# A change to a kernel

A Trainium2 kernel in raw Bass. Each change is traced through the code before it is run; then its result is given, and at the end why.

## The inputs

From the reference program:

~~~python
kernel_name = 'mk_prb_d1_jaxref_r8_8cc22e'
~~~

The reference program's inputs, by name, type and shape:

~~~text
L0_attn_x: float32 [32, 256, 128]
L0_attn_Wq: float32 [128, 128]
L0_attn_Wk: float32 [128, 128]
L0_attn_Wv: float32 [128, 256]
L0_attn_Wg: float32 [128, 256]
L0_attn_Wgk: float32 [128, 4]
L0_attn_bgk: float32 [4]
L0_attn_Wo: float32 [256, 128]
L0_attn_gnorm_w: float32 [64]
L0_ffn_gate_w: float32 [128, 8]
L0_ffn_w1: float32 [8, 128, 512]
L0_ffn_b1: float32 [8, 512]
L0_ffn_w2: float32 [8, 512, 128]
L0_ffn_b2: float32 [8, 128]
~~~

## The kernel

This version passes the check below. Parts that the changes do not touch are left out, as marked.

~~~python
from contextlib import ExitStack
import concourse.bass as bass
from concourse import mybir
ALU = mybir.AluOpType
ACT = mybir.ActivationFunctionType
AX = mybir.AxisListType
F32 = mybir.dt.float32
BF16 = mybir.dt.bfloat16
I32 = mybir.dt.int32
F32R = mybir.dt.float32r
P = 128
LN_EPS = 1e-5
RMS_EPS = 1e-5
# ... lines 14 to 30 left out
def build_layer(nc, x, Wq, Wk, Wv, Wg, Wgk, bgk, Wo, gnorm_w, gate_w, w1, b1, w2, b2, out):
    SEQS, SEQ, D = x.shape
    TOKENS = SEQS * SEQ
    TILES = TOKENS // P
    H = Wgk.shape[1]
    DK = Wq.shape[1] // H
    DV = Wv.shape[1] // H
    HV = H * DV
# ... lines 39 to 53 left out
    XW = D + 4
# ... lines 55 to 67 left out
    with ExitStack() as ctx:
# ... lines 69 to 74 left out
        ident = sb("ident", [P, P])
# ... lines 76 to 80 left out
        before = sb("before", [P, P], BF16)
# ... lines 82 to 90 left out
        neg_half = sb("neg_half", [P, 8])
# ... lines 92 to 101 left out
        wo_sb = sb("wo_sb", [P, 2, D])
# ... lines 103 to 108 left out
        x_all = sb("x_all", [P, TILES, XW])
# ... lines 110 to 114 left out
        vpe = sb("vpe", [P, TILES])
# ... lines 116 to 132 left out
        val = sb("val", [P, TILES, EXP])
        vmax = sb("vmax", [P, TILES])
        onehot = sb("onehot", [P, TILES, EXP], BF16)
# ... lines 136 to 142 left out
        slot_f = sb("slot_f", [P, TILES, EXP])
        pos = sb("pos", [P, TILES])
        pos_i = sb("pos_i", [P, TILES], I32)
# ... lines 146 to 149 left out
        x_hi = [sb(f"x_hi{j}", [P, SEQ], F32R) for j in range(2)]
        x_lo = [sb(f"x_lo{j}", [P, SEQ], F32R) for j in range(2)]
        gcB = [sb(f"gcB{j}", [P, 2 * H, P]) for j in range(2)]
        E = [sb(f"E{j}", [P, 2, H * P]) for j in range(2)]
        qb = sb("qb", [P, 2, SEQ])
        eqB = [sb(f"eqB{j}", [P, P]) for j in range(2)]
        qe = [sb(f"qe{j}", [P, P]) for j in range(2)]
        qk_sb = sb("qk_sb", [P, 2 * SEQ])
        kT = qk_sb[:, SEQ:2 * SEQ]
        v_sb = [sb(f"v_sb{j}", [P, 2, HV]) for j in range(2)]
        th = sb("th", [P, 2, HV])
        gate = [sb(f"gate{j}", [P, 2, HV]) for j in range(2)]
        kd = sb("kd", [P, H * DK])
        S_sb = sb("S_sb", [P, HV])
        pr = sb("pr", [P, 2, H * P])
        sq = sb("sq", [P, 2, HV])
        ms = [sb(f"ms{j}", [P, 2 * H]) for j in range(2)]
        msn = [sb(f"msn{j}", [P, 2 * H]) for j in range(2)]
        rms = [sb(f"rms{j}", [P, 2 * H]) for j in range(2)]
        og = sb("og", [P, 2, HV])
        on = sb("on", [P, 2, HV])
        oT = sb("oT", [P, 4, P])
        res = [sb(f"res{j}", [P, 2, D]) for j in range(2)]
        sidx = [sb(f"sidx{j}", [P, 1], I32) for j in range(R)]
        xg = [sb(f"xg{j}", [P, XW]) for j in range(R)]
        xgn = [sb(f"xgn{j}", [P, D]) for j in range(4)]
        xgT = [sb(f"xgT{j}", [P, P]) for j in range(2)]
        wbuf = [t[:].rearrange("p k n -> p (k n)")[:, 0:WB] for t in (gcB[0], gcB[1], E[0], E[1])]
        hid = [t[:].rearrange("p k (c n) -> p (k c) n", n=P) for t in (v_sb[0], th)]
        yb = [sb(f"yb{j}", [P, D]) for j in range(2)]
        yw = [sb(f"yw{j}", [P, D]) for j in range(R)]
        psQK = ps("psQK", [P, 512])
        psVG = ps("psVG", [P, 2, 512])
        psKS = ps("psKS", [P, 512])
        psA = ps("psA", [P, 2, 512])
        psO = ps("psO", [P, 512])
# ... lines 186 to 191 stand in the diff
        proj_loaded = sem("proj_loaded")
        w_loaded = sem("w_loaded")
        gc_stored = [sem(f"gc_stored{a}") for a in range(2)]
        eq_stored = [sem(f"eq_stored{a}") for a in range(2)]
        eqB_loaded = [sem(f"eqB_loaded{j}") for j in range(2)]
        gcB_loaded = [sem(f"gcB_loaded{j}") for j in range(2)]
        res_stored = [sem(f"res_stored{j}") for j in range(2)]
# ... lines 199 to 244 left out
        o_ready = sem("o_ready")
        q0_taken = sem("q0_taken")
        qe_ready = sem("qe_ready")
        oT_ps_ready = sem("oT_ps_ready")
        wo_ready = sem("wo_ready")
# ... lines 250 to 252 left out
        sq_ready = sem("sq_ready")
        e_ready = sem("e_ready")
        oT_copied = sem("oT_copied")
        dve_ms = sem("dve_ms")
        p_ready = sem("p_ready")
        kd_ready = sem("kd_ready")
        og_ready = sem("og_ready")
        dve_on = sem("dve_on")
        s_copied = sem("s_copied")
        gate_ready = sem("gate_ready")
        res_ready = sem("res_ready")
        e_masked = sem("e_masked")
        rms_ready = sem("rms_ready")
# ... lines 266 to 279 left out
        MS_N, Y_N = 2, 2
        LAST = SEQS - 1
# ... lines 282 to 286 left out
        def _(sp):
            def load_x(g):
                sp.dma_start(x_all[:, g * GT:(g + 1) * GT, 0:D], x_t[:, g * GT:(g + 1) * GT, :]).then_inc(x_loaded[g], 16)
# ... lines 290 to 292 left out
            for a in range(2):
                sp.dma_start(gn_col[a * DV:(a + 1) * DV, :], gnorm_w.rearrange("(d a) -> d a", a=1)).then_inc(small_loaded, 16)
# ... lines 295 to 310 left out
            def load_gc(i, j):
                s = i * 2 + j
                sp.dma_start(gcB[j][:].rearrange("p h t -> p (h t)"),
                             gc_dram[bass.ds(s * 2 * H, 2 * H), :].rearrange("r t -> (r t)").partition_broadcast(P)).then_inc(gcB_loaded[j], 16)
            def load_eq(i, j):
                s = i * 2 + j
                sp.dma_start(eqB[j][:], eq_dram[bass.ds((s * 2 + 1) * H, H), :].unsqueeze(1).to_broadcast([H, DK, P])).then_inc(eqB_loaded[j], 16)
            def store_res(i, j):
                s = i * 2 + j
                sp.wait_ge(res_ready, s + 1)
                sp.dma_start(out_t[:, bass.ds(s * 2, 2), :], res[j][:]).then_inc(res_stored[j], 16)
# ... lines 322 to 326 left out
            def step(i, j):
                s = i * 2 + j
                if inside(i, j, 2, SEQS):
                    sp.wait_ge(qe_ready, s + 1)
                    load_eq(i + 1, j)
                if inside(i, j, -3, SEQS):
                    store_res(*turn(i, j, -3, 2))
                if inside(i, j, 2, SEQS):
                    sp.wait_ge(e_ready, s + 1)
                    load_gc(i + 1, j)
# ... lines 337 to 361 left out
            sp.wait_ge(hi_ready, EXP * FC * D // SEQ)
            sp.wait_ge(lo_ready, EXP * FC * D // SEQ)
# ... lines 364 to 377 left out
            sp.wait_ge(placed, TILES * 16)
# ... lines 379 to 389 left out
            for j in range(2):
                sp.wait_ge(res_stored[j], SEQS // 2 * 16)
        @block.gpsimd
        def _(pool):
# ... lines 394 to 397 left out
            nc.gpsimd.memset(neg_half[:], -0.5).then_inc(first_consts, 1)
            nc.gpsimd.memset(ident[:], 1.0).then_inc(first_consts, 1)
# ... lines 400 to 402 left out
            nc.gpsimd.memset(centre[:], 1.0 - 1.0 / D).then_inc(first_consts, 1)
            pool.wait_ge(first_consts, 4)
            nc.gpsimd.affine_select(out=centre[:], in_=centre[:], pattern=[[1, P]], compare_op=ALU.is_equal,
                                    fill=-1.0 / D, base=0, channel_multiplier=-1).then_inc(first_consts, 1)
# ... lines 407 to 410 left out
            nc.gpsimd.memset(blank[:, :, D + 1:D + 2], float(TOKENS)).then_inc(blank_made, 1)
# ... lines 412 to 443 left out
            nc.gpsimd.tensor_copy(x_all[:, :, D + 1], ids[:]).then_inc(rows_made, 1)
            pool.wait_ge(proj_loaded, 4 * 16)
            nc.gpsimd.tensor_scalar(wq_sb[:], wq_sb[:], float(DK) ** -0.5, None, ALU.mult).then_inc(wq_scaled, 1)
# ... lines 447 to 450 left out
            def mask_dec(i, j):
# ... lines 452 to 454 left out
                nc.gpsimd.affine_select(out=E[j][:], in_=E[j][:], pattern=[[0, 2 * H], [1, P]], compare_op=ALU.is_ge,
                                        fill=0.0, base=0, channel_multiplier=-1).then_inc(e_masked, 1)
            def rms_step(i, j):
                s = i * 2 + j
                pool.wait_ge(dve_ms, (s + 1) * MS_N)
                nc.gpsimd.tensor_tensor(rms[j][:], msn[j][:], neg_half[:, 0:2 * H], ALU.pow).then_inc(rms_ready, 1)
            def row_terms():
                pool.wait_ge(dve_stats, 2 * STATS_N)
                pool.wait_ge(rstd_ready, 2)
                nc.gpsimd.tensor_scalar(neg_mean[:], msum[:], -0.5, None, ALU.mult).then_inc(rows_made, 1)
                pool.wait_ge(rows_made, 2)
                nc.gpsimd.tensor_tensor(x_all[:, :, D + 3], neg_mean[:], rstd[:], ALU.mult).then_inc(rows_made, 1)
            def scale_logits():
                pool.wait_ge(dve_route, ROUTE["onehot"])
                nc.gpsimd.tensor_tensor(d_all[:], d_all[:], rstd[:].unsqueeze(2).to_broadcast([P, TILES, EXP]), ALU.mult).then_inc(logits_scaled, 1)
            def place_rows(t):
                pool.sem_inc(tick, 1)
                nc.gpsimd.indirect_dma_start(out=sorted_dram, out_offset=bass.IndirectOffsetOnAxis(ap=pos_i[:, t:t + 1], axis=0),
                                             in_=x_all[:, t, :], in_offset=None).then_inc(placed, 16)
            def step(s):
                t = placed_by(s - 1)
                n = placed_by(s) - t
                if s == 0:
                    mask_dec(0, 0)
                    row_terms()
                if s >= 1:
                    if 2 <= s < SEQS:
                        pool.wait_ge(dve_on, s - 1)
                    if s == 1:
                        scale_logits()
                    rms_step(*divmod(s - 1, 2))
                if s == 2:
                    finish_band()
                if s == PLACE_FROM:
                    pool.wait_ge(dve_late, LATE)
                    pool.wait_ge(rows_made, 3)
                    pool.wait_ge(sort_cleared, CLEARS * 16)
                if n:
                    place_rows(t)
                if n == 3:
                    place_rows(t + 1)
                if s + 1 < SEQS:
                    if s >= 2:
                        pool.wait_ge(dve_on, s)
# ... lines 499 to 505 stand in the diff
                nc.gpsimd.tensor_copy(wbuf[b], w1b[:, bass.ds(e, 1), :].rearrange("p a n -> p (a n)")).then_inc(first_w, 1)
            for s in range(SEQS - 1):
                step(s)
            pool.wait_ge(dve_late, LATE + 3)
            pool.wait_ge(w_loaded, W_LOADS * 16)
# ... lines 511 to 517 stand in the diff
                b = i * R + j
                pool.wait_ge(dve_y, (b + 1) * Y_N)
                pool.wait_ge(sidx_ready, b + 1)
                nc.gpsimd.indirect_dma_start(out=out_rows, out_offset=bass.IndirectOffsetOnAxis(ap=sidx[j][:], axis=0),
                                             in_=yw[j][:], in_offset=None, bounds_check=TOKENS - 1, oob_is_err=False,
                                             compute_op=ALU.add).then_inc(scattered[j], 16)
            for j in range(2):
                pool.wait_ge(res_stored[j], SEQS // 2 * 16)
# ... lines 526 to 535 left out
        def _(pe):
            def transpose_x(g):
# ... lines 538 to 540 left out
                for k in range(GT):
                    last = nc.tensor.transpose(psA[:, g % 2, k * P:(k + 1) * P], x_all[:, g * GT + k, 0:D], ident[:])
# ... lines 543 to 552 left out
            ps_lgT = [psO, psKS, psO, psO]
# ... lines 554 to 589 left out
            def transpose_b1():
                pe.wait_ge(small_loaded, SMALL * 16)
                pe.wait_ge(lg_copied, 2)
                nc.tensor.transpose(psT[:, 3 * P:3 * P + EXP * FC], b1_rows[:], ident[0:EXP * FC, 0:EXP * FC]).then_inc(b1_ps_ready, 1)
# ... lines 594 to 608 left out
            def slots():
                pe.wait_ge(p_ready, (SLOTS_AT + 1) * 2)
# ... lines 611 to 619 left out
            def proj_qk(i, j):
# ... lines 621 to 624 left out
                if not (isinstance(i, int) and s == 0):
# ... lines 626 to 628 left out
                    else:
                        pe.wait_ge(qe_ready, s)
# ... lines 631 to 634 left out
            def proj_vg(i, j):
                s = i * 2 + j
                parts = [(x_hi[j], w_hi), (x_hi[j], w_lo), (x_lo[j], w_hi)]
                if not (isinstance(i, int) and s == 0):
# ... lines 639 to 641 left out
                    if not (isinstance(i, int) and s - 1 in BY_HALVES):
                        pe.wait_ge(p_ready, (s - 1) * 2 + 1)
# ... lines 644 to 647 left out
            def first_keys(i, j):
                s = i * 2 + j
                pe.wait_ge(qk_copied, s + 1)
                nc.tensor.transpose(psKS[:, 0:P], kT[:, 0:P], ident[:]).then_inc(k0_ready, 1)
            def scores(i, j):
                s = i * 2 + j
                pe.wait_ge(p_ready, s * 2)
# ... lines 655 to 664 left out
            def scores_by_halves(i, j):
                s = i * 2 + j
                if not (isinstance(i, int) and s == 0):
                    pe.wait_ge(p_ready, s * 2)
                for k in range(2):
                    for r in range(2):
                        rows_r = slice(r * 2 * DK, (r + 1) * 2 * DK)
                        last = nc.tensor.matmul(psA[:, r, k * SEQ:(k + 1) * SEQ].rearrange("p (b t) -> p b t", b=2), kT[rows_r, k * P:(k + 1) * P], qb[rows_r, :, k * P:(k + 1) * P],
# ... lines 673 to 675 left out
            def state(i, j):
# ... lines 677 to 679 left out
                for c in range(2):
                    last = nc.tensor.matmul(psKS[c * 2 * DK:(c + 1) * 2 * DK, HV:HV + 2 * DV], kd[:, c * 2 * DK:(c + 1) * 2 * DK],
                                            v_sb[j][:, 0, c * 2 * DV:(c + 1) * 2 * DV], start=True, stop=True)
                last.then_inc(s_ready, 1)
            def own_half(i, j, k):
                s = i * 2 + j
                if k == 0:
                    pe.wait_ge(p_ready, (s + 1) * 2)
                for h in range(H):
                    for c in range(2):
                        t = k * SEQ + h % 2 * P + c * P // 2
                        nc.tensor.matmul(psO[c * P // 2:(c + 1) * P // 2, k * HV + h * DV:k * HV + (h + 1) * DV], pr[:, h // 2, t:t + P // 2],
                                         v_sb[j][:, k, h * DV:(h + 1) * DV], start=(k == 0 and h == 0), stop=False,
                                         skip_group_check=True)
            def outputs(i, j):
                s = i * 2 + j
                if not (isinstance(i, int) and s == 0):
                    pe.wait_ge(og_ready, s)
                own_half(i, j, 0)
                own_half(i, j, 1)
                pe.wait_ge(s_copied, s + 1)
                pe.wait_ge(qe_ready, s + 1)
                for c in range(2):
                    last = nc.tensor.matmul(psO[c * P // 2:(c + 1) * P // 2, HV:2 * HV], qe[j][:, c * P // 2:(c + 1) * P // 2], S_sb[:],
                                            start=False, stop=(c == 1), skip_group_check=True)
                last.then_inc(o_ready, 1)
            def transpose_on(i, j):
                s = i * 2 + j
                pe.wait_ge(dve_on, (s + 1))
                if not (isinstance(i, int) and s == 0):
                    pe.wait_ge(res_ready, s)
                for k in range(2):
# ... lines 712 to 723 stand in the diff
                for k in range(2):
                    for a in range(2):
                        last = nc.tensor.matmul(psT[:, k * D:(k + 1) * D], oT[:, 2 * k + a, :], wo_sb[:, a, :],
                                                start=(a == 0), stop=(a == 1))
                last.then_inc(wo_ready, 1)
            def step(i, j, extra=None, ahead_of_outputs=None):
                first_keys(i, j)
                proj_qk(*turn(i, j, 1, 2))
                scores(i, j)
                project_out(*turn(i, j, -2, 2))
                if extra:
                    extra()
                proj_vg(*turn(i, j, 1, 2))
                state(i, j)
                if ahead_of_outputs:
                    ahead_of_outputs()
                outputs(i, j)
                transpose_on(*turn(i, j, -1, 2))
            xT_flat = xT_all[:].rearrange("p s n -> p (s n)")
            pe.wait_ge(first_consts, 3)
            for a in range(8):
                nc.tensor.matmul(psT[:, 0:P], ident[:], ident[:], start=True, stop=True)
# ... lines 746 to 805 left out
            step(2, 0, extra=block_ends, ahead_of_outputs=slots)
            step(2, 1)
            with pe.Fori(3, SEQS // 2 - 1) as i:
                for j in range(2):
                    step(i, j)
            last = SEQS // 2 - 1
            step(last, 0)
            psXT = [psQK, psKS]
            psY = [psA[:, 0, :], psA[:, 1, :]]
            def transpose_rows(i, j):
# ... lines 816 to 819 left out
                nc.tensor.transpose(psXT[j % 2][:, 0:P], xgn[j % 4][:], ident[:]).then_inc(xgT_ps_ready, 1)
# ... lines 821 to 833 left out
            def layer2(i, j, e):
                b = i * R + j
                pe.wait_ge(gelu_done, b + 1)
                if isinstance(i, int) and b < 2:
                    pe.wait_ge(p_ready, SEQS * 2)
                else:
                    pe.wait_ge(dve_y, (b - 2) * Y_N + 1)
                for c in range(FC):
                    last = nc.tensor.matmul(psY[j % 2][:, 0:D], hid[j % 2][:, c, :],
# ... lines 843 to 845 left out
            def expert_of(b):
                return pe.value_load(be[0:1, bass.ds(b, 1)], min_val=0, max_val=EXP - 1)
            def block_step(i, j):
                layer1(i, j)
                e = expert_of(i * R + j - 1)
                if not (isinstance(i, int) and i * R + j + 1 >= BLOCKS):
                    transpose_rows(*turn(i, j, 1, R))
                layer2(*turn(i, j, -1, R), e)
            pe.wait_ge(dve_late, LATE + 3)
            pe.wait_ge(w_loaded, W_LOADS * 16)
            first_keys(last, 1)
            scores_by_halves(last, 1)
            pe.wait_ge(qe_ready, SEQS)
# ... lines 859 to 879 stand in the diff
                block_step(0, j)
            for i in range(1, TURNS - 1):
                for j in range(R):
                    block_step(i, j)
            for j in range(TAIL):
                block_step(TURNS - 1, j)
            layer2(TURNS - 1, TAIL - 1, expert_of(BLOCKS - 1))
        @block.scalar
        def _(act):
# ... lines 889 to 892 left out
            act.dma_start(wvg_sb[:, 0:HV], Wv).then_inc(proj_loaded, 16)
            act.dma_start(wvg_sb[:, HV:2 * HV], Wg).then_inc(proj_loaded, 16)
            act.preload_act_table_set("natural_log_exp_and_others")
            xT_flat = xT_all[:].rearrange("p s n -> p (s n)")
            def copy_xT(g):
                act.wait_ge(xt_ps_ready, g + 1)
                nc.scalar.copy(xT_flat[:, g * GT * P:(g + 1) * GT * P], psA[:, g % 2, :]).then_inc(xT_copied, 1)
            def pad_wr():
                act.wait_ge(wr_centred, 1)
                act.wait_ge(first_consts, 6)
                nc.scalar.copy(wr_pad[:, 0:NL], psVG[:, 1, 0:NL]).then_inc(wr_padded, 1)
            def w_high():
                act.wait_ge(w_centred, 1)
                nc.scalar.copy(w_hi[:, 0:2 * P], psQK[:, 0:2 * P]).then_inc(w_hi_ready, 1)
                nc.scalar.copy(w_hi[:, 2 * P:2 * P + HV], psVG[:, 0, 0:HV]).then_inc(w_hi_ready, 1)
                nc.scalar.activation(w_hi[:, 2 * P + HV:], psVG[:, 0, HV:2 * HV], ACT.Copy, scale=0.5).then_inc(w_hi_ready, 1)
            ps_lgT = [psO, psKS, psO, psO]
            def copy_lgT(S):
# ... lines 911 to 913 left out
                nc.scalar.copy(lgT[S % 2], ps_lgT[S][:]).then_inc(lgT_copied, 1)
            def copy_lg(S):
                act.wait_ge(lg_ps_ready, S + 1)
                n = GT * GT
                nc.scalar.copy(lg[:, S * n:(S + 1) * n, :].rearrange("p (g k) n -> p g k n", k=GT),
                               psT[:].rearrange("p (k g n) -> p g k n", g=GT, n=LS)[:, :, :, 0:NL]).then_inc(lg_copied, 1)
            def log_var(a):
                act.wait_ge(dve_stats, (a + 1) * STATS_N)
                nc.scalar.activation(lnv[:], vpe[:, a * HT:(a + 1) * HT].unsqueeze(2).to_broadcast([P, HT, H]), ACT.Ln).then_inc(act_decay, 1)
# ... lines 923 to 930 left out
            def decay_rows(a):
                act.wait_ge(pe_decay, [1, 4][a])
                nc.scalar.copy(gcT[:, a, :], psT[:, 0:P]).then_inc(act_decay, 1)
# ... lines 934 to 938 left out
            def copy_b1():
                act.wait_ge(pe_decay, 1)
                nc.scalar.copy(w1b[:, :, FF:FF + FC], psT[:, 3 * P:3 * P + EXP * FC].rearrange("p (e c) -> p e c", c=FC)).then_inc(b1_copied, 1)
# ... lines 942 to 945 left out
            def copy_qk(i, j):
# ... lines 947 to 951 left out
                if isinstance(i, int) and s in BY_HALVES:
                    for b in range(2):
                        nc.scalar.activation(qb[:, b, :], psQK[:, 0:SEQ], ACT.Identity, scale=qmask[:, b:b + 1])
                    nc.scalar.copy(kT, psQK[:, SEQ:2 * SEQ]).then_inc(qk_copied, 1)
                else:
                    nc.scalar.copy(qk_sb[:], psQK[:]).then_inc(qk_copied, 1)
            def tanh(i, j):
# ... lines 959 to 962 left out
                for k in range(2):
                    last = nc.scalar.activation(th[:, k, :], psVG[:, k, HV:2 * HV], ACT.Tanh,
                                                scale=x_all[:, bass.ds(s * 2 + k, 1), D + 2:D + 3].rearrange("p a d -> p (a d)"))
                last.then_inc(th_ready, 1)
            def copy_v(i, j):
                s = i * 2 + j
                act.wait_ge(vg_ready, s + 1)
                if not (isinstance(i, int) and s < 2):
                    act.wait_ge(o_ready, s - 1)
                nc.scalar.copy(v_sb[j][:], psVG[:, :, 0:HV]).then_inc(v_copied, 1)
            def exp_dec(i, j):
                s = i * 2 + j
                act.wait_ge(gcB_loaded[j], (i + 1) * 16)
                if not (isinstance(i, int) and s < 2):
                    act.wait_ge(p_ready, (s - 1) * 2)
                for k in range(2):
                    for h in range(H):
                        last = nc.scalar.activation(E[j][:, k, h * P:(h + 1) * P], gcB[j][:, k * H + h, :], ACT.Exp,
                                                    bias=ngcf[:, bass.ds((s * 2 + k) * H + h, 1)])
                last.then_inc(e_ready, 1)
            def square(i, j):
                s = i * 2 + j
                act.wait_ge(o_ready, s + 1)
                if not (isinstance(i, int) and s == 0):
                    act.wait_ge(dve_ms, (s - 1) * MS_N + 1)
                nc.scalar.activation(sq[:].rearrange("p k n -> p (k n)"), psO[:], ACT.Square).then_inc(sq_ready, 1)
            def copy_oT(i, j):
                s = i * 2 + j
                act.wait_ge(oT_ps_ready, s + 1)
# ... lines 992 to 1001 stand in the diff
            def step(i, j, aside=None):
                if inside(i, j, 2, SEQS):
                    split_hi(*turn(i, j, 2, 2))
                if inside(i, j, -1, SEQS):
                    square(*turn(i, j, -1, 2))
                if inside(i, j, -2, SEQS):
                    copy_oT(*turn(i, j, -2, 2))
                if inside(i, j, 1, SEQS):
                    exp_dec(*turn(i, j, 1, 2))
                    copy_qk(*turn(i, j, 1, 2))
                if aside:
                    aside()
                if inside(i, j, 1, SEQS):
                    tanh(*turn(i, j, 1, 2))
                    copy_v(*turn(i, j, 1, 2))
# ... lines 1017 to 1066 left out
            square(0, 0)
# ... lines 1068 to 1075 left out
            step(1, 0, aside=soft_exps)
            step(1, 1)
            with act.Fori(2, SEQS // 2 - 1) as i:
                for j in range(2):
                    step(i, j)
            last = SEQS // 2 - 1
            for j in range(2):
                step(last, j)
            psXT = [psQK, psKS]
            def copy_rows(i, j):
# ... lines 1086 to 1089 left out
                nc.scalar.copy(xgT[j % 2][:], psXT[j % 2][:, 0:P]).then_inc(xgT_copied, 1)
            def gelu(i, j):
# ... lines 1092 to 1095 left out
                if isinstance(i, int) and b < 2:
                    act.wait_ge(*[(o_ready, SEQS - 1), (gate_ready, SEQS)][b])
                for c in range(FC):
                    last = nc.scalar.activation(hid[j % 2][:, c, :], psVG[:, j % 2, c * P:(c + 1) * P], ACT.Gelu,
                                                bias=wbuf[j % 4][:, FF + c:FF + c + 1])
                last.then_inc(gelu_done, 1)
            def block_step(i, j):
                if not (isinstance(i, int) and i * R + j + 1 >= BLOCKS):
                    copy_rows(*turn(i, j, 1, R))
# ... lines 1105 to 1117 stand in the diff
                block_step(0, j)
            with act.Fori(1, TURNS - 1) as i:
                for j in range(R):
                    block_step(i, j)
            for j in range(TAIL):
                block_step(TURNS - 1, j)
        @block.vector
        def _(dve):
            c_stats = Chain(dve, dve_stats, STATS_N)
            c_stats.begin(0)
            def statistics(g):
                dve.wait_ge(x_loaded[g], 16)
                for t in range(g * GT, (g + 1) * GT):
                    c_stats.up(nc.vector.bn_stats(stats[:, t, :], x_all[:, t, 0:D]))
            def variances(a):
# ... lines 1133 to 1135 left out
                c_stats.up(nc.vector.scalar_tensor_tensor(vpe[:, half], stats[:, half, 2], D * LN_EPS, stats[:, half, 5], ALU.add, ALU.add))
                c_stats.wait()
                c_stats.up(nc.vector.scalar_tensor_tensor(msq[:, half], mdif[:, half], 0.25, mdif[:, half], ALU.mult, ALU.mult))
                c_stats.wait()
                c_stats.up(nc.vector.scalar_tensor_tensor(vpe[:, half], vpe[:, half], 1.0 / D, msq[:, half], ALU.mult, ALU.add))
                c_stats.up(nc.vector.tensor_tensor(msum[:, half], stats[:, half, 1], stats[:, half, 4], ALU.add))
                assert c_stats.n == (a + 1) * STATS_N
# ... lines 1143 to 1148 left out
            def then(ins, name=None):
                c.up(ins)
                if name:
                    assert ROUTE[name] == c.n, (name, c.n)
                c.wait()
            def bc(ap, shape):
                return ap.to_broadcast(shape)
            zf = z[:].rearrange("p t h -> p (t h)")
            lnvf = lnv[:].rearrange("p t h -> p (t h)")
            def w_low():
# ... lines 1159 to 1161 left out
                nc.vector.tensor_tensor(w_lo[:, 2 * P:2 * P + HV], psVG[:, 0, 0:HV], w_hi[:, 2 * P:2 * P + HV].bitcast(F32), ALU.subtract).then_inc(w_split, 1)
                nc.vector.scalar_tensor_tensor(w_lo[:, 2 * P + HV:], psVG[:, 0, HV:2 * HV], 0.5, w_hi[:, 2 * P + HV:].bitcast(F32), ALU.mult, ALU.subtract).then_inc(w_split, 1)
            def decay_logits(a):
# ... lines 1165 to 1167 left out
                then(nc.vector.tensor_tensor(z[:], lg[:, half, EXP:NL], bc(rstd[:, half].unsqueeze(2), [P, HT, H]), ALU.mult))
                then(nc.vector.tensor_tensor(z[:], z[:], bc(bgk_bc[:].unsqueeze(1), [P, HT, H]), ALU.add))
                then(nc.vector.scalar_tensor_tensor(az[:], zf, -1.0, zf, ALU.mult, ALU.max), f"az{a}")
# ... lines 1171 to 1208 left out
            def read_slots():
                for n in range(2):
                    dve.wait_ge(slot_ready, n + 1)
                    half = slice(n * HT, (n + 1) * HT)
                    nc.vector.tensor_tensor(slot_f[:, half, :], psA[:, n, SEQ:2 * SEQ].rearrange("p (t e) -> p t e", e=EXP),
                                            onehot[:, half, :], ALU.mult).then_inc(slot_read, 1)
# ... lines 1215 to 1231 left out
            def scale_wo():
                dve.wait_ge(small_loaded, SMALL * 16)
                for a in range(2):
                    nc.vector.tensor_scalar(wo_sb[:, a, :], wo_raw[:, a, :], gn_col[:, 0:1], float(DV) ** 0.5, ALU.mult, ALU.mult).then_inc(wo_scaled, 1)
# ... lines 1236 to 1243 left out
            def mean_square(i, j):
                s = i * 2 + j
                c_ms.begin(s)
                dve.wait_ge(sq_ready, s + 1)
                c_ms.up(nc.vector.tensor_reduce(ms[j][:], sq[:].rearrange("p k (h d) -> p (k h) d", d=DV), AX.X, ALU.add))
                c_ms.wait()
                if not (isinstance(i, int) and s < 2):
                    dve.wait_ge(rms_ready, s - 1)
                c_ms.up(nc.vector.scalar_tensor_tensor(msn[j][:].rearrange("p (k h) -> p k h", h=H), ms[j][:].rearrange("p (k h) -> p k h", h=H), DV * RMS_EPS,
                                                       bc(vpe[:, bass.ds(s * 2, 2)].unsqueeze(2), [P, 2, H]), ALU.add, ALU.mult))
                c_ms.end()
            def take_q0():
                dve.wait_ge(qk_copied, 1)
                nc.vector.tensor_copy(qe[0][:], psQK[:, P:SEQ]).then_inc(q0_taken, 1)
            def scale_q0():
                dve.wait_ge(eqB_loaded[0], 16)
                dve.wait_ge(q0_taken, 1)
                nc.vector.tensor_tensor(qe[0][:], qe[0][:], eqB[0][:], ALU.mult).then_inc(qe_ready, 1)
            def scale_q(i, j):
# ... lines 1263 to 1265 left out
                if not (isinstance(i, int) and s < 2):
                    dve.wait_ge(o_ready, s - 1)
                nc.vector.tensor_tensor(qe[j][:], psQK[:, P:SEQ], eqB[j][:], ALU.mult).then_inc(qe_ready, 1)
            def probs(i, j):
                s = i * 2 + j
                dve.wait_ge(e_masked, s + 1)
                if not (isinstance(i, int) and s == 0):
                    dve.wait_ge(o_ready, s)
                if isinstance(i, int) and s in BY_HALVES:
                    for r in range(2):
                        dve.wait_ge(a_ready, s * 2 + r + 1)
                        nc.vector.tensor_tensor(pr[:, r, :].rearrange("p (k n) -> p k n", k=2), psA[:, r, :].rearrange("p (k n) -> p k n", k=2),
                                                E[j][:, :, r * SEQ:(r + 1) * SEQ], ALU.mult).then_inc(p_ready, 1)
                else:
                    for n, r in enumerate((1, 0)):
                        dve.wait_ge(a_ready, s * 2 + n + 1)
                        nc.vector.tensor_tensor(pr[:, r, :].rearrange("p (k b t) -> p b k t", k=2, b=2), ps_pair[r][:, :, 0:SEQ].rearrange("p b (k t) -> p b k t", k=2),
                                                E[j][:, :, r * SEQ:(r + 1) * SEQ].rearrange("p k (b t) -> p b k t", b=2), ALU.mult).then_inc(p_ready, 1)
            def decay_k(i, j):
                s = i * 2 + j
                dve.wait_ge(k0_ready, s + 1)
                nc.vector.tensor_tensor(kd[:].rearrange("p (h d) -> p h d", d=DK), psKS[:, 0:P].rearrange("p (h d) -> p h d", d=DK),
                                        bc(e_k[:, bass.ds(s * 2, 1), :].rearrange("p a h -> p (a h)").unsqueeze(2), [P, H, DK]), ALU.mult).then_inc(kd_ready, 1)
            def gated(i, j):
                s = i * 2 + j
                dve.wait_ge(sq_ready, s + 1)
                nc.vector.tensor_tensor(og[:].rearrange("p k n -> p (k n)"), psO[:], gate[j][:].rearrange("p k n -> p (k n)"), ALU.mult).then_inc(og_ready, 1)
            def normed(i, j):
                s = i * 2 + j
                dve.wait_ge(og_ready, s + 1)
                dve.wait_ge(rms_ready, s + 1)
                if not (isinstance(i, int) and s == 0):
                    dve.wait_ge(oT_ps_ready, s)
                nc.vector.tensor_tensor(on[:].rearrange("p k (h d) -> p (k h) d", d=DV), og[:].rearrange("p k (h d) -> p (k h) d", d=DV),
                                        bc(rms[j][:].unsqueeze(2), [P, 2 * H, DV]), ALU.mult).then_inc(dve_on, 1)
            def copy_state(i, j):
                s = i * 2 + j
                dve.wait_ge(s_ready, s + 1)
                if not (isinstance(i, int) and s == 0):
                    dve.wait_ge(o_ready, s)
                nc.vector.tensor_tensor(S_sb[:].rearrange("p (c n) -> p c n", c=2), bc(psKS[:, HV:HV + 2 * DV].unsqueeze(1), [P, 2, 2 * DV]),
                                        headmask[:].rearrange("p (c n) -> p c n", c=2), ALU.mult).then_inc(s_copied, 1)
            def make_gate(i, j):
                s = i * 2 + j
                dve.wait_ge(v_copied, s + 1)
                dve.wait_ge(th_ready, s + 1)
                nc.vector.scalar_tensor_tensor(gate[j][:], th[:], 1.0, psVG[:, :, HV:2 * HV], ALU.add, ALU.mult).then_inc(gate_ready, 1)
            def residual(i, j):
                s = i * 2 + j
                dve.wait_ge(wo_ready, s + 1)
# ... lines 1316 to 1321 stand in the diff
                if inside(i, j, 0, SEQS):
                    make_gate(i, j)
                if inside(i, j, 2, SEQS):
                    split_lo(*turn(i, j, 2, 2))
                if inside(i, j, -1, SEQS):
                    mean_square(*turn(i, j, -1, 2))
                if aside:
                    aside()
                if inside(i, j, 0, SEQS):
                    probs(i, j)
                    decay_k(i, j)
                if behind_keys:
                    behind_keys()
                if inside(i, j, -1, SEQS):
                    gated(*turn(i, j, -1, 2))
                if inside(i, j, 1, SEQS):
                    scale_q(*turn(i, j, 1, 2))
                if inside(i, j, -1, SEQS):
                    normed(*turn(i, j, -1, 2))
                if inside(i, j, 0, SEQS):
                    copy_state(i, j)
                if read:
                    read()
                if inside(i, j, -2, SEQS):
                    residual(*turn(i, j, -2, 2))
                if behind:
                    behind()
# ... lines 1349 to 1403 left out
            step(1, 1, aside=sum_exps, read=read_totals, behind=expert_blocks)
            dve.wait_ge(act_decay, 2 * DECAY_N)
            step(2, 0, aside=weights, behind_keys=read_ends, behind=slots_to_positions)
            step(2, 1, aside=past_ends)
            step(3, 0, aside=count_past)
            step(3, 1, aside=block_experts)
            step(4, 0)
            step(4, 1)
            c_late.end()
            with dve.Fori(5, SEQS // 2 - 1) as i:
                for j in range(2):
                    step(i, j)
            last = SEQS // 2 - 1
            step(last, 0)
            c_y = Chain(dve, dve_y, Y_N)
            psY = [psA[:, 0, :], psA[:, 1, :]]
            def expert_of(i, j):
                return dve.value_load(be[0:1, bass.ds(i * R + j, 1)], min_val=0, max_val=EXP - 1)
# ... lines 1422 to 1425 left out
            def norm_rows(i, j):
                b = i * R + j
                dve.wait_ge(xg_loaded[j], (i + 1) * 16)
                if not (isinstance(i, int) and b < 4):
                    dve.wait_ge(xgT_ps_ready, b - 3)
                nc.vector.tensor_scalar(xgn[j % 4][:], xg[j][:, 0:D], xg[j][:, D + 2:D + 3], xg[j][:, D + 3:D + 4], ALU.mult, ALU.add).then_inc(xgn_ready, 1)
            def weigh(i, j):
                b = i * R + j
                c_y.begin(b)
                if not (isinstance(i, int) and i == 0):
                    dve.wait_ge(scattered[j], i * 16)
                nc.vector.tensor_copy(sidx[j][:], xg[j][:, D + 1:D + 2]).then_inc(sidx_ready, 1)
                dve.wait_ge(y_ready, b + 1)
                c_y.up(nc.vector.tensor_tensor(yb[j % 2][:], psY[j % 2][:, 0:D], wbuf[j % 4][:, FF + FC:WB], ALU.add))
                c_y.wait()
                c_y.up(nc.vector.tensor_scalar(yw[j][:], yb[j % 2][:], xg[j][:, D:D + 1], None, ALU.mult))
                c_y.end()
            def block_step(i, j, e):
                if not (isinstance(i, int) and i * R + j + 3 >= BLOCKS):
                    copy_w(*turn(i, j, 3, R), e)
                if not (isinstance(i, int) and i * R + j + 3 >= BLOCKS):
                    norm_rows(*turn(i, j, 3, R))
                if j + 1 < R and not (isinstance(i, int) and i * R + j + 4 >= BLOCKS):
                    e = expert_of(*turn(i, j, 4, R))
                weigh(i, j)
                return e
            norm_rows(0, 0)
            make_gate(last, 1)
            mean_square(last, 0)
            gated(last, 0)
            decay_k(last, 1)
# ... lines 1457 to 1474 stand in the diff
            with dve.Fori(1, TURNS - 1) as i:
                e = expert_of(*turn(i, 0, 3, R))
                for j in range(R):
                    e = block_step(i, j, e)
            e = expert_of(TURNS - 1, 3)
            for j in range(TAIL):
                e = block_step(TURNS - 1, j, e)
# ... lines 1482 to 1486 left out
def placed_by(s):
    n = 0
    for k in range(PLACE_FROM, min(s, PLACE_TO) + 1):
        n += 3 if k % 2 == 0 or k in (PLACE_FROM, PLACE_TO) else 2
    return n
# ... lines 1492 to 1510 left out
~~~

## The check

Each version is built for the chip and then run in the instruction-level simulator with its race detector on. The run must end, and the outputs must be finite and agree with the reference within bounds. A version can fail by a data race, a semaphore race, a deadlock, NaN or inf, wrong values, a read of memory that it has not written, or a refusal by the build. The simulator fills memory that was never written with NaN and refuses most reads of bytes that still belong to an earlier tile.

## Change 1, to the kernel above

~~~diff
--- before.py
+++ after.py
@@ -186,6 +186,7 @@
         psT = ps("psT", [P, 512])
         ps_terms = [psKS[:, 0:2 * HC], psT[:, P:P + 2 * HC]]
         lgT = [t[:].rearrange("p k n -> p (k n)") for t in (og, on)]
+        oT_last = sq[:].rearrange("p k (a t) -> p (k a) t", t=P)
         x_loaded = [sem(f"x_loaded{g}") for g in range(GROUPS)]
         wr_loaded = sem("wr_loaded")
         small_loaded = sem("small_loaded")
@@ -499,7 +500,7 @@
                     mask_dec(*divmod(s + 1, 2))
                 if n:
                     place_rows(t + n - 1)
-            assert placed_by(SEQS) == TILES
+            assert placed_by(LAST) == TILES
             def first_weights(b, free):
                 pool.wait_ge(*free)
                 e = pool.value_load(be[0:1, b:b + 1], min_val=0, max_val=EXP - 1)
@@ -511,7 +512,10 @@
             first_weights(0, (e_ready, SEQS - 1))
             step(SEQS - 1)
             first_weights(1, (e_ready, SEQS))
-            step(SEQS)
+            for k in range(2):
+                pool.wait_ge(dve_ms, LAST * MS_N + (k + 1) * 2)
+                nc.gpsimd.tensor_tensor(rms[1][:, k * H:(k + 1) * H], msn[1][:, k * H:(k + 1) * H], neg_half[:, 0:H], ALU.pow).then_inc(rms_ready, 1)
+            pool.wait_ge(dve_on, SEQS + 1)
             first_weights(2, (p_ready, SEQS * 2 - 2))
             first_weights(3, (p_ready, SEQS * 2))
             def scatter(i, j):
@@ -712,12 +716,35 @@
                     for a in range(2):
                         last = nc.tensor.transpose(psT[:, (2 * k + a) * P:(2 * k + a + 1) * P], on[:, k, a * P:(a + 1) * P], ident[:])
                 last.then_inc(oT_ps_ready, 1)
-            def transpose_last_on():
-                pe.wait_ge(dve_on, SEQS)
+            def transpose_last_on(k):
+                pe.wait_ge(dve_on, SEQS + k)
+                for a in range(2):
+                    last = nc.tensor.transpose(psO[:, (2 * k + a) * P:(2 * k + a + 1) * P], on[:, k, a * P:(a + 1) * P], ident[:])
+                last.then_inc(oT_ps_ready, 1)
+            def project_last():
+                pe.wait_ge(oT_copied, SEQS + 1)
                 for k in range(2):
                     for a in range(2):
-                        last = nc.tensor.transpose(psO[:, (2 * k + a) * P:(2 * k + a + 1) * P], on[:, k, a * P:(a + 1) * P], ident[:])
-                last.then_inc(oT_ps_ready, 1)
+                        last = nc.tensor.matmul(psO[:, k * D:(k + 1) * D], oT_last[:, 2 * k + a, :], wo_sb[:, a, :],
+                                                start=(a == 0), stop=(a == 1))
+                last.then_inc(wo_ready, 1)
+            def outputs_last():
+                pe.wait_ge(og_ready, LAST)
+                for r in range(2):
+                    pe.wait_ge(p_ready, LAST * 2 + r + 1)
+                    for k in range(2):
+                        for h in (2 * r, 2 * r + 1):
+                            for c in range(2):
+                                t = k * SEQ + h % 2 * P + c * P // 2
+                                nc.tensor.matmul(psO[c * P // 2:(c + 1) * P // 2, k * HV + h * DV:k * HV + (h + 1) * DV], pr[:, r, t:t + P // 2],
+                                                 v_sb[1][:, k, h * DV:(h + 1) * DV], start=(k == 0 and h == 0), stop=False,
+                                                 skip_group_check=True)
+                pe.wait_ge(s_copied, SEQS)
+                pe.wait_ge(qe_ready, SEQS)
+                for c in range(2):
+                    last = nc.tensor.matmul(psO[c * P // 2:(c + 1) * P // 2, HV:2 * HV], qe[1][:, c * P // 2:(c + 1) * P // 2], S_sb[:],
+                                            start=False, stop=(c == 1), skip_group_check=True)
+                last.then_inc(o_ready, 1)
             def project_out(i, j):
                 s = i * 2 + j
                 pe.wait_ge(oT_copied, s + 1)
@@ -859,21 +886,21 @@
             transpose_rows(0, 0)
             project_out(last - 1, 1)
             state(last, 1)
-            outputs(last, 1)
+            outputs_last()
             transpose_rows(0, 1)
             pe.wait_ge(gate_ready, SEQS)
             layer1(0, 0)
             e0 = expert_of(0)
+            transpose_on(last, 0)
             layer1(0, 1)
-            transpose_on(last, 0)
+            e1 = expert_of(1)
             transpose_rows(0, 2)
+            transpose_last_on(0)
             layer2(0, 0, e0)
+            transpose_last_on(1)
             project_out(last, 0)
-            transpose_last_on()
+            project_last()
             layer1(0, 2)
-            e1 = expert_of(1)
-            pe.wait_ge(res_ready, SEQS - 1)
-            project_out(last, 1)
             transpose_rows(0, 3)
             layer2(0, 1, e1)
             for j in range(3, R):
@@ -992,10 +1019,14 @@
                 if not (isinstance(i, int) and s == 0):
                     act.wait_ge(wo_ready, s)
                 nc.scalar.copy(oT[:].rearrange("p a t -> p (a t)"), psT[:]).then_inc(oT_copied, 1)
-            def copy_last_oT():
-                act.wait_ge(oT_ps_ready, SEQS)
-                act.wait_ge(wo_ready, SEQS - 1)
-                nc.scalar.copy(oT[:].rearrange("p a t -> p (a t)"), psO[:]).then_inc(oT_copied, 1)
+            def copy_last_oT(k):
+                act.wait_ge(oT_ps_ready, SEQS + k)
+                nc.scalar.copy(sq[:, k, :], psO[:, k * HV:(k + 1) * HV]).then_inc(oT_copied, 1)
+            def square_last():
+                act.wait_ge(o_ready, SEQS)
+                act.wait_ge(dve_ms, (LAST - 1) * MS_N + 1)
+                for k in range(2):
+                    nc.scalar.activation(sq[:, k, :], psO[:, k * HV:(k + 1) * HV], ACT.Square).then_inc(sq_ready, 1)
             def split_hi(i, j):
                 s = i * 2 + j
                 nc.scalar.copy(x_hi[j][:], xT_all[:, bass.ds(s, 1), :].rearrange("p a n -> p (a n)")).then_inc(hi_ready, 1)
@@ -1105,13 +1136,14 @@
                 gelu(i, j)
             nc.scalar.activation(warm[:], neg_half[:], ACT.Gelu)
             copy_rows(0, 0)
-            square(last, 1)
+            square_last()
             copy_rows(0, 1)
             gelu(0, 0)
             copy_oT(last, 0)
+            copy_last_oT(0)
+            copy_last_oT(1)
             copy_rows(0, 2)
             gelu(0, 1)
-            copy_last_oT()
             copy_rows(0, 3)
             gelu(0, 2)
             for j in range(3, R):
@@ -1316,6 +1348,29 @@
                 if not (isinstance(i, int) and s < 2):
                     dve.wait_ge(res_stored[j], i * 16)
                 nc.vector.tensor_tensor(res[j][:], psT[:, 0:2 * D].rearrange("p (k d) -> p k d", d=D), x_all[:, bass.ds(s * 2, 2), 0:D],
+                                        ALU.add).then_inc(res_ready, 1)
+            def mean_square_last():
+                dve.wait_ge(rms_ready, LAST - 1)
+                for k in range(2):
+                    dve.wait_ge(sq_ready, SEQS + k)
+                    nc.vector.tensor_reduce(ms[1][:, k * H:(k + 1) * H], sq[:, k, :].rearrange("p (h d) -> p h d", d=DV), AX.X, ALU.add).then_inc(dve_ms, 1)
+                    dve.wait_ge(dve_ms, LAST * MS_N + 2 * k + 1)
+                    nc.vector.scalar_tensor_tensor(msn[1][:, k * H:(k + 1) * H], ms[1][:, k * H:(k + 1) * H], DV * RMS_EPS,
+                                                   vpe[:, LAST * 2 + k:LAST * 2 + k + 1].to_broadcast([P, H]), ALU.add, ALU.mult).then_inc(dve_ms, 1)
+            def gated_last():
+                dve.wait_ge(sq_ready, SEQS + 1)
+                dve.wait_ge(dve_on, SEQS - 1)
+                nc.vector.tensor_tensor(og[:].rearrange("p k n -> p (k n)"), psO[:], gate[1][:].rearrange("p k n -> p (k n)"), ALU.mult).then_inc(og_ready, 1)
+            def normed_last(k):
+                dve.wait_ge(og_ready, SEQS)
+                dve.wait_ge(rms_ready, SEQS + k)
+                dve.wait_ge(oT_ps_ready, SEQS - 1)
+                nc.vector.tensor_tensor(on[:, k, :].rearrange("p (h d) -> p h d", d=DV), og[:, k, :].rearrange("p (h d) -> p h d", d=DV),
+                                        bc(rms[1][:, k * H:(k + 1) * H].unsqueeze(2), [P, H, DV]), ALU.mult).then_inc(dve_on, 1)
+            def residual_last():
+                dve.wait_ge(wo_ready, SEQS)
+                dve.wait_ge(res_stored[1], (SEQS // 2 - 1) * 16)
+                nc.vector.tensor_tensor(res[1][:], psO[:, 0:2 * D].rearrange("p (k d) -> p k d", d=D), x_all[:, LAST * 2:LAST * 2 + 2, 0:D],
                                         ALU.add).then_inc(res_ready, 1)
             def step(i, j, aside=None, behind_keys=None, read=None, behind=None):
                 s = i * 2 + j
@@ -1457,18 +1512,18 @@
             probs(last, 1)
             copy_state(last, 1)
             norm_rows(0, 1)
+            norm_rows(0, 2)
             normed(last, 0)
-            mean_square(last, 1)
             residual(last - 1, 1)
-            dve.wait_ge(dve_on, SEQS - 1)
-            gated(last, 1)
-            norm_rows(0, 2)
-            normed(last, 1)
+            mean_square_last()
+            gated_last()
+            normed_last(0)
+            normed_last(1)
+            e = expert_of(0, 4)
+            norm_rows(0, 3)
+            weigh(0, 0)
             residual(last, 0)
-            norm_rows(0, 3)
-            e = expert_of(0, 4)
-            weigh(0, 0)
-            residual(last, 1)
+            residual_last()
             e = block_step(0, 1, e)
             for j in range(2, R):
                 e = block_step(0, j, e)
~~~

### Trace

1. Hunks in order.
- Names: `oT_last` is a view of `sq` as [P,4,128].
- Pool assert: `placed_by(LAST) == TILES`.
- Pool tail: `step(SEQS)` becomes two half-width pow ops into `rms[1]`, then a wait on `dve_on`.
- PE helpers: `transpose_last_on(k)`, `project_last` and `outputs_last`, all on bank psO, with `oT_ps_ready`, `wo_ready`, `o_ready`.
- PE tail order: the transposes move around layer2(0,0), and the `res_ready` wait is removed.
- ACT helpers: `copy_last_oT(k)` from psO into sq, and `square_last` in halves.
- ACT tail: both last copies come after `copy_oT(last, 0)`.
- DVE helpers: `mean_square_last`, `gated_last`, `normed_last(k)`, `residual_last`.
- DVE tail order: norm_rows(0,2), expert_of and weigh move.

2. Sizes. psO is [P,512] and `psO[..., HV:2 * HV]` ends it, so HV = 256. kT has P rows for H*DK, and eqB broadcasts [H, DK, P] over P rows. sq[:, k, :] is 256 wide, and "(k a) t" with t=128 gives index 2k+a, as `project_last` uses. psO holds 512 fp32 = 2 KiB, one bank.

3. Can the assert fail, or can placements be lost with `step(SEQS)`? In the passing code, step(SEQS) ran `rms_step` for LAST before any place_rows. That needed o_ready = SEQS, which came after PE's transpose_rows(0,0). Those rows come from the sorted table, behind sp's `wait_ge(placed, TILES * 16)`. A placement left to step(SEQS) would have hung that version, so placed_by(LAST) already equals TILES. The other branches of step(SEQS) are off (s+1 < SEQS false, 2 <= s < SEQS false).

4. outputs_last. Is psO free at its first write? It waits `og_ready` LAST, which is gated(last,0), itself behind that sequence's square. Order r=0: k=0, h=0 starts for c=0 (partitions 0-63) and c=1 (64-127), which are separate quadrants. Every later matmul has start False in disjoint columns, so it overwrites on clear bits, and the qe product adds on 256:512. The operand pr[:, r, t:...] with t up to 256+128+64 matches the old addressing. p_ready 2*LAST+1 stands for r=0 under the BY_HALVES order. BY_HALVES itself is left out, but scores_by_halves(last, 1) is what PE issues. These waits hold.

5. Half statistics. sq_ready stands at SEQS-1 before `square_last`, then reaches SEQS and SEQS+1; DVE waits `SEQS + k`. dve_ms stands at 2*LAST, then +1 reduce, +2 product, +3, +4. The inner waits are +1 and +3, and Pool waits +2 and +4. rms_ready goes from SEQS-1 to SEQS and SEQS+1, matching `normed_last`. rms[1] was last read by normed at s=LAST-2, and Pool's step(SEQS-1) waited dve_on LAST-1. msn[1] is guarded by rms_ready LAST-1, whose Pool wait also covers the old reads of ms[1]. Counts agree.

6. Is the sq reuse safe? copy_last_oT(0) writes sq[:,0] after oT_ps_ready SEQS, which follows dve_on SEQS, rms_ready SEQS, and the completed reduce of half 0. Half 1 has the same chain one later. PE reads `oT_last` after oT_copied SEQS+1, both copies (SEQS-1 + 2). Values are the transposes in the right slots.

7. Deadlock. PE before transpose_on(last,0) needs first weights 0 and 1, issued by Pool ahead of its pow waits. transpose_on needs res_ready LAST-1, from residual(last-1,1), which DVE runs before mean_square_last. normed_last waits oT_ps_ready SEQS-1, from transpose_on(last,0). layer2(0,0) needs gelu_done 1, issued by ACT before the copies. Pool's wait on dve_on SEQS+1 delays weights 2 and 3, which PE needs only at layer1(0,2), after project_last. transpose_rows(0,2) needs norm_rows(0,2), now early. weigh(0,0) needs layer2(0,0), which lies after dve_on SEQS. No cycle appears in printed lines.

8. Removed `res_ready` wait: the last projection formerly reused psT, read by residual(last,0). It now goes to psO, so that reader is not disturbed. residual_last reads psO after wo_ready SEQS; no later printed PE write uses psO.

9. psO between readers and PE. The first write by transpose_last_on(0) waits dve_on SEQS. normed_last(0) waited og_ready SEQS, and gated_last waited sq_ready SEQS+1, so both squares and the gate read are finished. The first transpose pair is sound.

10. What about the second pair? PE runs `transpose_last_on(0)`, `layer2(0, 0, e0)`, `transpose_last_on(1)`. The last waits only `dve_on, SEQS + k` = SEQS+1 and writes psO columns 256:512. ACT runs `copy_last_oT(0)` after oT_ps_ready SEQS, reading psO columns 0:256. Different columns, but one bank and the same 128 partitions. The Trainium skill's "PSUM — Partial Sum Buffer" says a TensorE write and a ScalarE read of one bank and quadrant collide even on disjoint columns, and asks for guarding by bank.

11. Does anything order that pair? For copy before transpose, PE would have to wait on oT_copied SEQS; its first such wait is `pe.wait_ge(oT_copied, SEQS + 1)` in project_last, later. layer2(0,0) waits gelu_done 1 and p_ready SEQS*2; gelu(0,0) precedes the copies on ACT and says nothing of them. dve_on SEQS+1 comes from normed_last(1), which waits og_ready, rms_ready and oT_ps_ready SEQS-1, none raised by the copy. In the other direction ACT's copy waits only SEQS, reached before the second pair. Hence the two are unordered.

12. Can they meet in time? ACT's 256-column read begins when the first pair ends. PE meanwhile does FC matmuls of 128 columns, and normed_last(1) follows normed_last(0) directly on DVE. If ACT is late (copy_oT(last,0) before it), the overlap grows. The old code held the bank apart: one transpose group, then one whole copy. The surrounding code also keeps readers of one bank apart, as `gated` waits sq_ready for a bank ACT is merely reading.

13. Remaining: copy_last_oT(1) waits oT_ps_ready SEQS+1, and project_last waits both copies, so that side is guarded. neg_half[:, 0:H], the vpe broadcast and the psO transposes in fp32 are legal operands.

14. Weighing: arithmetic, counts and progress hold. The one fault is the unguarded psO bank shared by copy_last_oT(0) and transpose_last_on(1). Forecast: the race detector reports a PSUM bank conflict; doubt remains only over whether it marks disjoint columns when timing happens to separate them.

Verdict before the run: it fails with a data race (chance of passing: 24 in 100).

### Result

The version failed with a data race.

~~~text
PsumBankConflict: PSUM bank conflict (core 0): PE WRITE(psO) and the earlier Activation READ(psO) both use PSUM bank 6, partitions 0-31, and nothing orders them: the earlier instruction is Activation instruction #544 and engine PE is only synchronized with Activation instructions through #542.
Prior Instruction I-6678 : ACT TensorCopy wait:S[oT_ps_ready]>=32 out=[dt.float32@sq_set:[[512, 128], [1, 256]]] in=[dt.float32@psO_set:[[512, 128], [1, 256]]]  update:S[oT_copied]++1
Current Instruction I-2731 :  PE Matmult wait:S[dve_on]>=33 out=[dt.float32@psO_set+256:[[512, 128], [1, 128]]] in=[dt.float32@ident_set:[[128, 128], [1, 128]], dt.float32@on_set+256:[[512, 128], [1, 128]]] start_tensor_calc=True stop_tensor_calc=True is_transpose=True tile_size=(128, 128) tile_position=(0, 0) 
~~~

## Trying a fix

Steps 10 and 11 found it: Activation #544 (I-6678, waiting oT_ps_ready>=32) is `copy_last_oT(0)`; PE's I-2731 (dve_on>=33) opens `transpose_last_on(1)`; both use bank 6. PE must wait for `oT_copied` at SEQS before that second pair.

~~~diff
--- before.py
+++ after.py
@@ -719,4 +719,6 @@
             def transpose_last_on(k):
                 pe.wait_ge(dve_on, SEQS + k)
+                if k == 1:
+                    pe.wait_ge(oT_copied, SEQS)
                 for a in range(2):
                     last = nc.tensor.transpose(psO[:, (2 * k + a) * P:(2 * k + a + 1) * P], on[:, k, a * P:(a + 1) * P], ident[:])
~~~

`copy_oT(last, 0)` brings oT_copied to SEQS - 1 and `copy_last_oT(0)` to SEQS, so the wait orders that read before the second pair. The copy needs the first pair and gelu(0, 0), both fed by earlier PE work, so no cycle appears. `project_last` already waits for both copies. The remaining risk is a second fault hidden behind this one, in the reordered tail or left-out helpers. Chance of passing: 84 in 100.

The patched version passed the check.

The run confirms that `pe.wait_ge(oT_copied, SEQS)` removes the conflict and that no second fault stops the reordered tail in the check; the patched version was not run on a chip. The patch cures the fault, because the wait counts exactly the first half's copy. It gives up the overlap of that copy with the second transposes, and PE holds `project_out(last, 0)` behind it too. The split into halves stays.

## Why change 1 failed

The deciding rule is in the Trainium skill's "PSUM — Partial Sum Buffer": a TensorE write and a ScalarE read of one bank and quadrant at once raise `PSUM_COLLISION`, disjoint columns included, and colliding reads mostly return wrong data. Before the change all four transposes preceded a single `oT_ps_ready` increment, so no PE write into psO followed while ACT copied. A chip would be harmed whenever the two overlap; not run.

The trace in hindsight. The forecast before the first run was right. Steps 10 and 11 decided it.

Step 3 holds. Its order, in which the last `o_ready` comes after `transpose_rows(0, 0)`, is that of the old PE list. The link from sp's wait on `placed` to the row loads rests partly on left-out lines, but the build got past the assert, which settles the conclusion.

Step 7 is false in one detail: it says that PE needs first weights 0 and 1 before `transpose_on(last, 0)`. The diff moves that call ahead of `layer1(0, 1)`, so only `layer1(0, 0)` stands before it, and the weights of block 1 are needed only afterwards. The slip asks for more than the code does, so it hides no cycle.

Step 4 left BY_HALVES unseen, and step 7 speaks only for printed lines. The failing run stopped at the conflict. The patched version, which differs by one wait, ran to the end with right values, which bears out the counts and the progress of the tail. The doubt in step 14 about disjoint columns is settled: the checker marks the bank.

When a whole-bank PSUM write and its copy are split into halves, check that the engine writing the second half waits for the other engine's read of the first, or that this read waits for the write of the second half, or that the halves lie in different banks or different quadrants; disjoint columns of one bank and quadrant are not enough.
